# Completion signalling for the opening feature loads split between the Sync and Activation queues

A Trainium2 kernel in raw Bass, reviewed for correctness before it was run.

## The reference

~~~python
import numpy as np
import jax
import jax.numpy as jnp
def _softmax(x, axis=-1):
    return jax.nn.softmax(x, axis=axis)
def _gelu(x):
    return jax.nn.gelu(x, approximate=True)
def _silu(x):
    return jax.nn.silu(x)
def _sigmoid(x):
    return jax.nn.sigmoid(x)
def _layernorm(x, axis=-1, eps=1e-05):
    m = jnp.mean(x, axis=axis, keepdims=True)
    v = jnp.var(x, axis=axis, keepdims=True)
    return (x - m) / jnp.sqrt(v + eps)
def _scatter_add(tgt, idx, src, axis=0):
    return tgt.at[idx].add(src)
def _segment_sum(src, seg, n):
    return jax.ops.segment_sum(src, seg, n)
kernel_name = 'mk_rec_standalone_d1_rec_r8_2b2dd8'
def setup_inputs(seed: int=0):
    np.random.seed(seed)
    _w = jnp.asarray
    def _rec_inputs():
        import jax
        import jax.numpy as jnp
        _rk = jax.random.key(seed)
        r_features = jax.random.uniform(jax.random.fold_in(_rk, 1), (1024, 2, 5128), jnp.float32, 0.0, 1)
        r_stm = 0.00782532 + 1.00527 * jax.random.normal(jax.random.fold_in(_rk, 2), (1024, 2, 1), jnp.float32)
        return (r_features, r_stm)
    r_features, r_stm = _rec_inputs()
    def _L0_rec_setup():
        import jax, jax.numpy as jnp
        import numpy as np
        B, P, NUM_FEATURES, M = (512, 2, 5128, 512)
        key = jax.random.key(seed)
        ks = jax.random.split(key, 8)
        return {'features': jax.random.uniform(ks[0], (B, P, NUM_FEATURES), dtype=jnp.float32), 'stm': jax.random.normal(ks[1], (B, P, 1), dtype=jnp.float32), 'W_ft': jax.random.normal(ks[2], (M, NUM_FEATURES), dtype=jnp.float32) * 0.01, 'b_ft': jax.random.normal(ks[3], (M,), dtype=jnp.float32) * 0.01, 'W1': jax.random.normal(ks[4], (32, 2 * M), dtype=jnp.float32) * 0.05, 'b1': jax.random.normal(ks[5], (32,), dtype=jnp.float32) * 0.05, 'W2': jax.random.normal(ks[6], (1, 32), dtype=jnp.float32) * 0.1, 'b2': jax.random.normal(ks[7], (1,), dtype=jnp.float32) * 0.1}
    _L0_rec_all = _L0_rec_setup()
    _L0_rec_in = {k: v for k, v in _L0_rec_all.items() if k in ('W_ft', 'b_ft', 'W1', 'b1', 'W2', 'b2')}
    del _L0_rec_all
    return {'r_features': r_features, 'r_stm': r_stm, 'L0_rec_W_ft': _L0_rec_in['W_ft'], 'L0_rec_b_ft': _L0_rec_in['b_ft'], 'L0_rec_W1': _L0_rec_in['W1'], 'L0_rec_b1': _L0_rec_in['b1'], 'L0_rec_W2': _L0_rec_in['W2'], 'L0_rec_b2': _L0_rec_in['b2']}
def reference(r_features, r_stm, L0_rec_W_ft, L0_rec_b_ft, L0_rec_W1, L0_rec_b1, L0_rec_W2, L0_rec_b2):
    import jax
    import jax.numpy as jnp
    def _L0_rec_ref(features, stm, W_ft, b_ft, W1, b1, W2, b2):
        import jax, jax.numpy as jnp
        import numpy as np
        B, P, NUM_FEATURES, M = (512, 2, 5128, 512)
        w = jnp.einsum('bpf,mf->bpm', features, W_ft) + b_ft
        accumulator = stm * w
        l1_x = jnp.clip(accumulator, 0.0, 1.0).reshape(features.shape[0], -1)
        l2_x = jnp.clip(l1_x @ W1.T + b1, 0.0, 1.0)
        return l2_x @ W2.T + b2
    y = _L0_rec_ref(r_features, r_stm, L0_rec_W_ft, L0_rec_b_ft, L0_rec_W1, L0_rec_b1, L0_rec_W2, L0_rec_b2)
    return y
_drawn_inputs = setup_inputs
def setup_inputs(seed=0):
    import zlib
    import numpy as np
    out = dict(_drawn_inputs(seed))
    spreads = {}
    factors = {'L0_rec_b_ft': 2.797}
    for name, (base, spread) in spreads.items():
        noise = np.random.default_rng([zlib.crc32(name.encode()), seed]).standard_normal(out[name].shape)
        drawn = base * np.exp(spread * noise) if base else spread * noise
        out[name] = jnp.asarray(drawn.astype(out[name].dtype))
    for name, factor in factors.items():
        out[name] = (out[name] * factor).astype(out[name].dtype)
    return out
~~~

## The kernel before

This version failed with a semaphore race:

~~~text
SemaphoreRace: Activation (I-402) waits for semaphore $130 open_x_late >= 16, which can be met by Activation (I-395) (incremented it to 16) and also by Activation (I-396) (incremented it to 32): on hardware the wait may pass after either.
~~~

~~~python
from contextlib import ExitStack
import concourse.bass as bass
from concourse import mybir
F32 = mybir.dt.float32
F32R = mybir.dt.float32r
ALU = mybir.AluOpType
ACT = mybir.ActivationFunctionType
P = 128
BANK = 512
SHARE = 320
HALF = 256
WARM_UP = 15
K_PAIRS = 20
COLS = 1024
MH = 256
PASSES = 3
STEPS = PASSES * K_PAIRS + K_PAIRS // 2
STAGED = 4
OPEN = 12
RAW = 6
RAW_HOME = 4
HI = 3
OPEN_HALVES = ((0, 0), (1, 0), (2, 0), (0, 1), (3, 0), (1, 1), (2, 1), (3, 1)) + tuple(
    (g, pos) for g in range(STAGED, OPEN) for pos in range(2))
TURN = 2 * K_PAIRS
LATE_S2 = STAGED
CLOSING = ((0, 0, 0, BANK), (1, 1, 0, BANK), (2, 2, 0, BANK), (3, 3, 0, HALF), (3, 4, HALF, BANK))
HALVES = (((0, 0, 0), (1, 1, 4)), ((1, 1, 0), (0, 0, 4)), ((1, 0, 0), (0, 1, 4)), ((0, 0, 0), (1, 1, 0)))
def pass_of(g):
    f = min(g // K_PAIRS, PASSES)
    return f, g - f * K_PAIRS
def feature_net(nc, head, x_p, w_p, x_rest, w_rest, stm, b_ft, w1_t, b1, w2_t, b2, out):
    L1 = w1_t.shape[2]
    Q = P // L1
    QB = BANK // Q
    M = 2 * MH
    UT = M // P
    PERSP = COLS // BANK
    KT1 = PERSP * UT
    R = 8
    ctx = ExitStack()
    with ctx:
        base = (nc.sbuf_base + 63) // 64 * 64
        place = [base]
        def sb(name, shape, dt=F32, at=None):
            nbytes = 4
            for n in shape[1:]:
                nbytes *= n
            offset = place[0] if at is None else at
            if at is None:
                place[0] += (nbytes + 63) // 64 * 64
            return nc.alloc_sbuf_tensor_at(name, shape, dt, offset=offset)
        def sem(name):
            return ctx.enter_context(nc.semaphore(name))
        CST = 2 * RAW_HOME
        TST = CST + 4
        KEPT = 2 * RAW
        OUT = TST + 8
        xs_at = place[0]
        xs = sb("xs", [P, TST + K_PAIRS, COLS])
        x_lo = [sb("x_lo_home", [P, CST, COLS], F32R, at=xs_at),
                sb("x_lo_early", [P, 4, COLS], F32R, at=xs_at + 4 * CST * COLS),
                sb("x_lo_late", [P, 4, COLS], F32R, at=xs_at + 4 * TST * COLS)]
        ws_at = place[0]
        ws = sb("ws", [P, KEPT + K_PAIRS, MH])
        w_lo = sb("w_lo", [P, RAW, 2, MH], F32R, at=ws_at)
        x_hi = sb("x_hi", [P, HI, 2, COLS], F32R)
        w_hi = sb("w_hi", [P, HI, 2, MH], F32R)
        c_at = place[0]
        c_early = sb("c_early", [P, 2, 2 * COLS])
        c_late = sb("c_late", [P, 2, 2 * COLS], at=xs_at + 4 * CST * COLS)
        c_all = [c_early[:, 0, :], c_early[:, 1, :], c_late[:, 0, :], c_late[:, 1, :]]
        open_x = sb("open_x", [P, STAGED, COLS], at=c_at)
        head_in = sb("head_in", [P, BANK + MH], at=c_at + 4 * (STAGED * COLS - BANK))
        xr_raw = sb("xr_raw", [P, 2, COLS], at=c_at)
        wr_raw = sb("wr_raw", [P, 2, MH], at=c_at + 8 * COLS)
        xr_low = sb("xr_low", [P, 2, COLS], F32R, at=c_at)
        wr_low = sb("wr_low", [P, 2, MH], F32R, at=c_at + 8 * COLS)
        xr_at = place[0]
        xr = sb("xr", [P, 2, COLS], F32R)
        open_w = sb("open_w", [P, STAGED, MH], at=xr_at)
        wr = sb("wr", [P, 2, MH], F32R)
        stm_at = xs_at + 4 * (TST + 4) * COLS
        stm_all = sb("stm_all", [P, 2, COLS], at=stm_at)
        hid = sb("hid", [P, 2, QB], at=stm_at + 8 * COLS)
        res = sb("res", [Q, 2, QB], at=stm_at + 9 * COLS)
        b_ft_col = sb("b_ft_col", [P, UT])
        w1_sb = sb("w1_sb", [P, KT1, L1])
        b1_col = sb("b1_col", [P, 1])
        zero = sb("zero", [P, QB])
        w2_diag = sb("w2_diag", [P, Q])
        b2_col = sb("b2_col", [Q, 1])
        idle = sb("idle", [P, BANK // 2], mybir.dt.bfloat16)
        sums = ctx.enter_context(nc.psum_tensor("sums", [P, 8, BANK], F32))
        x_loaded = [sem(f"x_loaded{j}") for j in range(RAW)]
        w_loaded = [sem(f"w_loaded{j}") for j in range(RAW)]
        t_loaded = [sem(f"t_loaded{j}") for j in range(RAW)]
        s_loaded = [sem(f"s_loaded{j}") for j in range(RAW)]
        open_w_loaded = [sem(f"open_w_loaded{j}") for j in range(STAGED)]
        head_in_loaded = [sem(f"head_in_loaded{j}") for j in range(2)]
        open_x_late = sem("open_x_late")
        open_x_loaded = [sem(f"open_x_loaded{j}") for j in range(STAGED)]
        open_hi = sem("open_hi")
        open_lo = sem("open_lo")
        share_hi = sem("share_hi")
        a_done = sem("a_done")
        x_sum = sem("x_sum")
        w_sum = sem("w_sum")
        s_kept = sem("s_kept")
        x_hi_ready = sem("x_hi_ready")
        w_hi_ready = sem("w_hi_ready")
        x_lo_ready = sem("x_lo_ready")
        w_lo_ready = sem("w_lo_ready")
        step_done = sem("step_done")
        bank_full = sem("bank_full")
        drained = sem("drained")
        seeded = sem("seeded")
        half_moved = sem("half_moved")
        idle_zeroed = sem("idle_zeroed")
        rest_loaded = sem("rest_loaded")
        rest_hi = sem("rest_hi")
        rest_low = sem("rest_low")
        rest_ready = sem("rest_ready")
        rest_full = sem("rest_full")
        const_zeroed = sem("const_zeroed")
        zero_built = sem("zero_built")
        b_loaded = sem("b_loaded")
        head_loaded = sem("head_loaded")
        stm_loaded = sem("stm_loaded")
        c_sum = sem("c_sum")
        act_ready = sem("act_ready")
        last_sum = sem("last_sum")
        l1_seeded = sem("l1_seeded")
        l1_summed = sem("l1_summed")
        hid_ready = sem("hid_ready")
        l2_full = sem("l2_full")
        res_ready = sem("res_ready")
        stored = sem("stored")
        REST_DMAS = P // (2 * R) + Q
        HEAD_DMAS = 1 + 3 * Q
        def slot(g):
            return g % RAW if g < TURN else (g - TURN) % RAW
        def raw_x(g):
            n = slot(g)
            if n < RAW_HOME:
                return 2 * n
            return (CST if g < TURN else TST) + 2 * (n - RAW_HOME)
        def raw_w(g):
            return 2 * slot(g)
        def x_pair(g):
            f, k = pass_of(g)
            i = raw_x(g)
            j = TST + k if f < 2 else i + 1
            return xs[:, i:j + 1:j - i, :]
        def low_x(g):
            n = slot(g)
            if n < RAW_HOME:
                return x_lo[0][:, 2 * n:2 * n + 2, :]
            n = 2 * (n - RAW_HOME)
            return x_lo[1 if g < TURN else 2][:, n:n + 2, :]
        def w_pair(g):
            f, k = pass_of(g)
            i = raw_w(g)
            j = KEPT + k if f == 1 else i + 1
            return ws[:, i:j + 1:j - i, :]
        def loads_x(g):
            f, _ = pass_of(g)
            return 0 if g < STAGED else 2 if f == PASSES else 1
        def loads_w(g):
            f, _ = pass_of(g)
            return 2 if f == PASSES else 1
        def x_count(g):
            return 16 * sum(loads_x(i) for i in range(g + 1) if slot(i) == slot(g))
        def w_count(g):
            return 16 * sum(loads_w(i) for i in range(g + 1) if slot(i) == slot(g))
        def t_count(k):
            return 16 * (k // RAW + 1)
        def later(g):
            return g - OPEN + 1
        def pieces(g, pos):
            if pos == 0 and g < 2 or pos == 1 and g < STAGED:
                return (0, BANK), (BANK, COLS)
            return ((0, COLS),)
        def halves_before(n):
            return sum(1 + len(pieces(*half)) for half in OPEN_HALVES[:n])
        def open_b11(g, a, b):
            if g:
                return open_x[:, STAGED - 1 - g, a:b]
            return head_in[:, a:b] if b <= BANK else open_x[:, STAGED - 1, a - BANK:b - BANK]
        def open_a11(g):
            return open_w[:, g, :] if g else head_in[:, BANK:]
        def highs_before(n):
            return halves_before(n) - 1
        def x_sums(g):
            return g + 1 + min(g + 1, STAGED)
        def kept_count(g):
            f, k = pass_of(g)
            if f == 0:
                return max(g + 1 - LATE_S2, 0)
            return K_PAIRS - LATE_S2 + k + 1 if f == 1 and k < LATE_S2 else K_PAIRS
        block = ctx.enter_context(nc.Block())
        @block.sync
        def _(sp):
            sp.dma_start(head_in[0:P // 2, :], head[0:P // 2, :]).then_inc(head_in_loaded[0], 16)
            sp.dma_start(open_x[0:P // 2, STAGED - 1, 0:BANK], x_p[0, 0:P // 2, 0, BANK:COLS])\
                .then_inc(open_x_loaded[0], 16)
            sp.dma_start(open_w[:, 1, :], w_p[1, :, 0, :]).then_inc(open_w_loaded[1], 16)
            for g, pos in OPEN_HALVES[1:2 * STAGED]:
                if pos == 0:
                    if g > 1:
                        sp.dma_start(open_w[:, g, :], w_p[g, :, 0, :]).then_inc(open_w_loaded[g], 16)
                    rows = P // 2 if g == 1 else P
                    sp.dma_start(open_x[0:rows, STAGED - 1 - g, :], x_p[g, 0:rows, 0, :])\
                        .then_inc(open_x_loaded[g], 16)
                else:
                    sp.dma_start(ws[:, raw_w(g) + 1, :], w_p[g, :, 1, :]).then_inc(w_loaded[g], 16)
                    sp.dma_start(ws[:, KEPT + g, :], w_p[g, :, 2, :]).then_inc(s_loaded[g], 16)
                    sp.dma_start(xs[:, TST + g, :], x_p[g, :, 1, :]).then_inc(t_loaded[g], 16)
            for g in range(STAGED, STEPS):
                f, k = pass_of(g)
                if g in (TURN + RAW_HOME, TURN + RAW_HOME + 1):
                    sp.wait_ge(x_sum, x_sums(TURN + 2 * (g - TURN - RAW_HOME) + 1))
                elif TURN <= g < TURN + RAW_HOME:
                    sp.wait_ge(step_done, g - RAW_HOME + 1)
                elif g >= RAW:
                    sp.wait_ge(step_done, g - RAW + 1)
                i, j, n = raw_w(g), raw_x(g), slot(g)
                if f == 0:
                    sp.dma_start(ws[:, i:i + 2, :], w_p[k, :, 0:2, :]).then_inc(w_loaded[n], 16)
                    sp.dma_start(ws[:, KEPT + k, :], w_p[k, :, 2, :]).then_inc(s_loaded[n], 16)
                    sp.dma_start(xs[:, j, :], x_p[k, :, 0, :]).then_inc(x_loaded[n], 16)
                    sp.dma_start(xs[:, TST + k, :], x_p[k, :, 1, :]).then_inc(t_loaded[n], 16)
                elif f == 1:
                    sp.dma_start(ws[:, i:i + 2, :], w_p[k, :, 0:2, :]).then_inc(w_loaded[n], 16)
                    sp.dma_start(xs[:, j:j + 2, :], x_p[k, :, 1:3, :]).then_inc(x_loaded[n], 16)
                elif f == 2:
                    sp.dma_start(ws[:, i:i + 2, :], w_p[k, :, 2:4, :]).then_inc(w_loaded[n], 16)
                    sp.dma_start(xs[:, j:j + 2, :], x_p[k, :, 2:4, :]).then_inc(x_loaded[n], 16)
                else:
                    for pos in range(2):
                        sp.dma_start(ws[:, i + pos, :], w_p[2 * k + pos, :, 3, :]).then_inc(w_loaded[n], 16)
                        sp.dma_start(xs[:, j + pos, :], x_p[2 * k + pos, :, 3, :]).then_inc(x_loaded[n], 16)
                if g == TURN + 10:
                    sp.wait_ge(x_sum, x_sums(TURN + 5))
                    sp.dma_start(stm_all[:, :, :].rearrange("p h n -> p (h n)"),
                                 stm.rearrange("(a n) -> a n", a=1).broadcast_to([P, 2 * COLS]))\
                        .then_inc(stm_loaded, 16)
            for n, h in enumerate((1, 0)):
                sp.wait_ge(res_ready, n + 1)
                sp.dma_start(out.rearrange("(h q n) -> h q n", h=2, q=Q)[h], res[:, h, :]).then_inc(stored, 16)
            sp.wait_ge(stored, 32)
        @block.gpsimd
        def _(pool):
            pool.memset(zero[:, :], 0.0).then_inc(zero_built, 1)
            pool.memset(w2_diag[:, :], 0.0).then_inc(const_zeroed, 1)
            pool.wait_ge(step_done, 9)
            pool.dma_start(b_ft_col[:, :], b_ft).then_inc(b_loaded, 16)
            pool.dma_start(xr_raw[:, :, :], x_rest).then_inc(rest_loaded, 16)
            pool.dma_start(wr_raw[:, :, :], w_rest).then_inc(rest_loaded, 16)
            pool.dma_start(w1_sb[:, :, :], w1_t).then_inc(head_loaded, 16)
            pool.wait_ge(const_zeroed, 1)
            for q in range(Q):
                pool.dma_start(b1_col[q * L1:(q + 1) * L1, :], b1).then_inc(head_loaded, 16)
                pool.dma_start(w2_diag[q * L1:(q + 1) * L1, q:q + 1], w2_t).then_inc(head_loaded, 16)
                pool.dma_start(b2_col[q:q + 1, :], b2).then_inc(head_loaded, 16)
            pool.wait_ge(rest_low, 1)
            for q in range(2 * R, P, 4 * R):
                pool.dma_start(wr[q:q + 2 * R, :, :].bitcast(F32), wr_low[q:q + 2 * R, :, :].bitcast(F32))\
                    .then_inc(rest_ready, 16)
            pool.wait_ge(rest_low, 2)
            for q in range(R, P, 2 * R):
                pool.dma_start(xr[q:q + R, :, :].bitcast(F32), xr_low[q:q + R, :, :].bitcast(F32))\
                    .then_inc(rest_ready, 16)
        @block.scalar
        def _(sc):
            def open_half(n, g, pos):
                if g >= HI:
                    sc.wait_ge(step_done if pos else a_done, g - HI + 1)
                if (g, pos) == (0, 0):
                    for j in range(2):
                        sc.wait_ge(head_in_loaded[j], 16)
                    nc.scalar.activation(x_hi[:, 0, 0, 0:SHARE], open_b11(0, 0, SHARE), ACT.Copy).then_inc(open_hi, 1)
                    sc.wait_ge(open_x_loaded[0], 16)
                    sc.wait_ge(open_x_late, 16)
                    nc.scalar.activation(x_hi[:, 0, 0, BANK:COLS], open_b11(0, BANK, COLS), ACT.Copy)\
                        .then_inc(open_hi, 1)
                elif pos == 0 and g < STAGED:
                    sc.wait_ge(open_w_loaded[g], 16)
                    nc.scalar.activation(w_hi[:, g % HI, 0, :], open_a11(g), ACT.Copy).then_inc(open_hi, 1)
                    sc.wait_ge(open_x_loaded[g], 16)
                    if g == 1:
                        sc.wait_ge(open_x_late, 32)
                    for a, b in pieces(g, 0):
                        nc.scalar.activation(x_hi[:, g % HI, 0, a:b], open_b11(g, a, b), ACT.Copy).then_inc(open_hi, 1)
                elif pos == 0:
                    sc.wait_ge(w_loaded[slot(g)], w_count(g))
                    nc.scalar.activation(w_hi[:, g % HI, 0, :], ws[:, raw_w(g), :], ACT.Copy).then_inc(open_hi, 1)
                    sc.wait_ge(x_loaded[slot(g)], x_count(g))
                    nc.scalar.activation(x_hi[:, g % HI, 0, :], xs[:, raw_x(g), :], ACT.Copy).then_inc(open_hi, 1)
                else:
                    sc.wait_ge(w_sum, g + 1)
                    nc.scalar.activation(w_hi[:, g % HI, 1, :], ws[:, raw_w(g) + 1, :], ACT.Copy)\
                        .then_inc(open_hi, 1)
                    parts = pieces(g, 1)
                    for i, (a, b) in enumerate(parts):
                        sc.wait_ge(x_sum, x_sums(g) - len(parts) + i + 1)
                        nc.scalar.activation(x_hi[:, g % HI, 1, a:b], xs[:, TST + g, a:b], ACT.Copy)\
                            .then_inc(open_hi, 1)
            def round_step(g):
                f, k = pass_of(g)
                sc.wait_ge(step_done, g - HI + 1)
                if f < PASSES:
                    sc.wait_ge(w_sum, g + 1)
                    if f == 1 and k < LATE_S2:
                        sc.wait_ge(s_kept, kept_count(g))
                else:
                    sc.wait_ge(w_loaded[slot(g)], w_count(g))
                nc.scalar.activation(w_hi[:, g % HI, :, :], w_pair(g), ACT.Copy).then_inc(w_hi_ready, 1)
                if f < PASSES:
                    sc.wait_ge(x_sum, x_sums(g))
                else:
                    sc.wait_ge(x_loaded[slot(g)], x_count(g))
                nc.scalar.activation(x_hi[:, g % HI, :, :], x_pair(g), ACT.Copy).then_inc(x_hi_ready, 1)
            def seed(b):
                sc.wait_ge(drained, 16 + b + 1)
                nc.scalar.activation(sums[:, b, :], c_all[0][:, b * BANK:(b + 1) * BANK], ACT.Identity,
                                     bias=b_ft_col[:, b // 2:b // 2 + 1]).then_inc(seeded, 1)
            def seed_again(b):
                sc.wait_ge(c_sum, 4)
                sc.wait_ge(drained, 16 + b + 1)
                nc.scalar.activation(sums[:, b, :], c_all[3][:, (b - 4) * BANK:(b - 3) * BANK], ACT.Copy)\
                    .then_inc(seeded, 1)
            def drain(f, banks=range(8)):
                for b in banks:
                    if b < 7:
                        sc.wait_ge(bank_full, 7 * f + b + 1)
                    else:
                        sc.wait_ge(step_done, K_PAIRS * (f + 1))
                    half, n = divmod(b, 4)
                    src = sums[:, b, :]
                    cols = slice(n * BANK, (n + 1) * BANK)
                    if f == 0:
                        nc.scalar.activation(c_all[half][:, cols], src, ACT.Copy).then_inc(drained, 1)
                    elif f == 1:
                        bias = b_ft_col[:, 2 + n // 2:3 + n // 2]
                        if half == 0:
                            nc.scalar.activation(c_all[2][:, cols], src, ACT.Copy).then_inc(drained, 1)
                        else:
                            nc.scalar.activation(c_all[3][:, cols], src, ACT.Identity, bias=bias)\
                                .then_inc(drained, 1)
                    else:
                        m = 2 * half + n // 2
                        to = xs[:, OUT + 2 * half + n // 2, (n % 2) * BANK:(n % 2 + 1) * BANK]
                        nc.scalar.activation(to, src, ACT.Identity, bias=b_ft_col[:, m:m + 1])\
                            .then_inc(drained, 1)
                        if 2 <= b <= 3:
                            seed(b - 2)
                        if b == 3:
                            seed(2)
                            seed(3)
            sc.dma_start(head_in[P // 2:P, :], head[P // 2:P, :]).then_inc(head_in_loaded[1], 16)
            sc.dma_start(open_x[P // 2:P, STAGED - 1, 0:BANK], x_p[0, P // 2:P, 0, BANK:COLS])\
                .then_inc(open_x_late, 16)
            sc.dma_start(open_x[P // 2:P, STAGED - 2, :], x_p[1, P // 2:P, 0, :]).then_inc(open_x_late, 16)
            for n, (g, pos) in enumerate(OPEN_HALVES):
                open_half(n, g, pos)
            for g in range(OPEN, STEPS):
                if g == 14:
                    sc.wait_ge(rest_loaded, 16 * 2)
                    nc.scalar.activation(wr[:, :, :], wr_raw[:, :, :], ACT.Copy).then_inc(rest_hi, 1)
                if g == 15:
                    nc.scalar.activation(xr[:, :, :], xr_raw[:, :, :], ACT.Copy).then_inc(rest_hi, 1)
                if g == K_PAIRS + 2:
                    sc.wait_ge(rest_ready, 16 * REST_DMAS)
                    drain(0)
                if g == TURN + 2:
                    sc.wait_ge(b_loaded, 16)
                    drain(1)
                if g == 3 * K_PAIRS + 1:
                    drain(2, range(4))
                if g == 3 * K_PAIRS + 2:
                    drain(2, range(4, 8))
                if g == 3 * K_PAIRS + 5:
                    for b in range(4, 8):
                        seed_again(b)
                round_step(g)
            sc.wait_ge(head_loaded, 16 * HEAD_DMAS)
            sc.wait_ge(zero_built, 1)
            sc.wait_ge(c_sum, 14)
            for n in range(2):
                nc.scalar.activation(sums[:, 6 + n, 0:QB], zero[:, :], ACT.Identity,
                                     bias=b1_col[:, 0:1]).then_inc(l1_seeded, 1)
            sc.wait_ge(step_done, STEPS - 2)
            nc.scalar.activation(sums[:, 4, HALF:BANK], sums[:, 3, HALF:BANK], ACT.Copy).then_inc(half_moved, 1)
        @block.vector
        def _(dve):
            def open_low(n, g, pos):
                before = highs_before(n)
                if pos == 0 and g < STAGED:
                    w_src = open_a11(g)
                else:
                    w_src = ws[:, raw_w(g) + pos, :]
                if n == 0:
                    dve.wait_ge(share_hi, 1)
                else:
                    dve.wait_ge(open_hi, before + 1)
                nc.vector.tensor_tensor(w_lo[:, slot(g), pos, :], w_src, w_hi[:, g % HI, pos, :].bitcast(F32),
                                        ALU.subtract).then_inc(open_lo, 1)
                if n == 0:
                    dve.wait_ge(share_hi, 2)
                for i, (a, b) in enumerate(pieces(g, pos)):
                    dve.wait_ge(open_hi, before + 2 + i)
                    if pos == 0 and g < STAGED:
                        x_src = open_b11(g, a, b)
                    else:
                        x_src = xs[:, TST + g if pos else raw_x(g), a:b]
                    nc.vector.tensor_tensor(low_x(g)[:, pos, a:b], x_src,
                                            x_hi[:, g % HI, pos, a:b].bitcast(F32), ALU.subtract)\
                        .then_inc(open_lo, 1)
            def sums_of(g):
                f, k = pass_of(g)
                i, j, n = raw_w(g), raw_x(g), slot(g)
                staged = g < STAGED
                dve.wait_ge(w_loaded[n], w_count(g))
                if f == 0:
                    if 0 < g < STAGED:
                        dve.wait_ge(open_w_loaded[g], 16)
                    dve.wait_ge(s_loaded[n], t_count(k))
                    nc.vector.tensor_tensor(ws[:, i + 1, :], ws[:, i + 1, :], ws[:, KEPT + k, :], ALU.add)\
                        .then_inc(w_sum, 1)
                    dve.wait_ge(t_loaded[n], t_count(k))
                    if staged:
                        dve.wait_ge(open_x_loaded[g], 16)
                        if g < 2:
                            dve.wait_ge(open_x_late, 32)
                    else:
                        dve.wait_ge(x_loaded[n], x_count(g))
                    for a, b in pieces(g, 1):
                        b11 = open_b11(g, a, b) if staged else xs[:, j, a:b]
                        nc.vector.tensor_tensor(xs[:, TST + k, a:b], xs[:, TST + k, a:b], b11, ALU.subtract).then_inc(x_sum, 1)
                    if k >= LATE_S2:
                        dve.wait_ge(w_sum, g + 1)
                        nc.vector.tensor_tensor(ws[:, KEPT + k, :], ws[:, i + 1, :], ws[:, i, :], ALU.subtract)\
                            .then_inc(s_kept, 1)
                elif f == 1:
                    nc.vector.tensor_tensor(ws[:, i, :], ws[:, i, :], ws[:, i + 1, :], ALU.subtract)\
                        .then_inc(w_sum, 1)
                    if k < LATE_S2:
                        dve.wait_ge(w_sum, g + 1)
                        nc.vector.tensor_tensor(ws[:, KEPT + k, :], ws[:, KEPT + k, :], ws[:, i, :], ALU.subtract)\
                            .then_inc(s_kept, 1)
                    dve.wait_ge(x_loaded[n], x_count(g))
                    nc.vector.tensor_tensor(x_pair(g), xs[:, j + 1:j + 2, :].broadcast_to([P, 2, COLS]),
                                            x_pair(g), ALU.subtract).then_inc(x_sum, 1)
                elif f == 2:
                    dve.wait_ge(s_kept, K_PAIRS)
                    nc.vector.tensor_tensor(ws[:, i + 1, :], ws[:, i + 1, :], ws[:, KEPT + k, :], ALU.subtract)\
                        .then_inc(w_sum, 1)
                    dve.wait_ge(x_loaded[n], x_count(g))
                    nc.vector.tensor_tensor(xs[:, j + 1, :], xs[:, j + 1, :], xs[:, TST + k, :], ALU.subtract)\
                        .then_inc(x_sum, 1)
            def low_step(g):
                dve.wait_ge(s_kept, kept_count(g))
                dve.wait_ge(w_hi_ready, later(g))
                nc.vector.tensor_tensor(w_lo[:, slot(g), :, :], w_pair(g),
                                        w_hi[:, g % HI, :, :].bitcast(F32), ALU.subtract).then_inc(w_lo_ready, 1)
                dve.wait_ge(x_hi_ready, later(g))
                nc.vector.tensor_tensor(low_x(g), x_pair(g),
                                        x_hi[:, g % HI, :, :].bitcast(F32), ALU.subtract).then_inc(x_lo_ready, 1)
            def combine(block_, m, other, after):
                cols = slice(m * COLS, (m + 1) * COLS)
                dve.wait_ge(drained, after)
                nc.vector.tensor_tensor(c_all[block_][:, cols], c_all[block_][:, cols], other, ALU.add)\
                    .then_inc(c_sum, 1)
            def scale(block_, h, m, src, summed):
                cols = slice(m * COLS, (m + 1) * COLS)
                dve.wait_ge(stm_loaded, 16)
                dve.wait_ge(c_sum, summed)
                nc.vector.tensor_tensor(c_all[block_][:, cols], src, stm_all[:, h, :], ALU.mult)\
                    .then_inc(c_sum, 1)
            def clip(block_, summed):
                dve.wait_ge(c_sum, summed)
                nc.vector.tensor_scalar(c_all[block_][:, :], c_all[block_][:, :], 0.0, 1.0, ALU.max, ALU.min)\
                    .then_inc(act_ready, 1)
            def hidden(n, h):
                dve.wait_ge(l1_summed, n + 1)
                nc.vector.tensor_scalar(hid[:, h, :], sums[:, 6 + n, 0:QB], 0.0, 1.0,
                                        ALU.max, ALU.min).then_inc(hid_ready, 1)
            def result(n, h):
                dve.wait_ge(head_loaded, 16 * HEAD_DMAS)
                dve.wait_ge(l2_full, n + 1)
                nc.vector.tensor_scalar(res[:, h, :], sums[0:Q, 4 + n, 0:QB],
                                        b2_col[:, 0:1], None, ALU.add).then_inc(res_ready, 1)
            nc.vector.memset(idle[:, :], 0.0).then_inc(idle_zeroed, 1)
            for j in range(2):
                dve.wait_ge(head_in_loaded[j], 16)
            nc.vector.tensor_copy(w_hi[:, 0, 0, :], open_a11(0)).then_inc(share_hi, 1)
            nc.vector.tensor_copy(x_hi[:, 0, 0, SHARE:BANK], open_b11(0, SHARE, BANK)).then_inc(share_hi, 1)
            for n, (g, pos) in enumerate(OPEN_HALVES):
                if pos if g < STAGED else not pos:
                    sums_of(g)
                open_low(n, g, pos)
            sums_of(OPEN)
            fourth = PASSES * K_PAIRS
            for g in range(OPEN, STEPS):
                low_first = TURN - 1 <= g < TURN + 3
                if low_first:
                    low_step(g)
                if g + 1 < STEPS:
                    sums_of(g + 1)
                if not low_first:
                    low_step(g)
                if g == 14:
                    dve.wait_ge(rest_hi, 1)
                    nc.vector.tensor_tensor(wr_low[:, :, :], wr_raw[:, :, :], wr[:, :, :].bitcast(F32),
                                            ALU.subtract).then_inc(rest_low, 1)
                if g == 15:
                    dve.wait_ge(rest_hi, 2)
                    nc.vector.tensor_tensor(xr_low[:, :, :], xr_raw[:, :, :], xr[:, :, :].bitcast(F32),
                                            ALU.subtract).then_inc(rest_low, 1)
                for m in range(2):
                    cols = slice(m * COLS, (m + 1) * COLS)
                    if g == TURN + 5 + m:
                        combine(3, m, c_all[2][:, cols], 16)
                    if g == TURN + 8 + m:
                        dve.wait_ge(c_sum, m + 1)
                        combine(3, m, c_all[1][:, cols], 16)
                    if g == fourth:
                        combine(1, m, xs[:, OUT + m, :], 20)
                    if g == fourth + 1:
                        scale(1, 1, m, c_all[1][:, cols], m + 5)
                    if g == fourth + 3:
                        combine(2, m, xs[:, OUT + 2 + m, :], 24)
                    if g == fourth + 4:
                        scale(2, 0, m, c_all[2][:, cols], m + 9)
                if g == fourth + 2:
                    clip(1, 8)
                if g == fourth + 5:
                    clip(2, 12)
                    dve.wait_ge(rest_full, 1)
                    for m in range(2):
                        scale(3, 1, m, sums[:, 4 + 2 * m:6 + 2 * m, :].rearrange("p b n -> p (b n)"), 12)
                if g == fourth + 6:
                    clip(3, 14)
            hidden(0, 1)
            for n, (b, src, lo, hi) in enumerate(CLOSING):
                cols = slice(b * BANK + lo, b * BANK + hi)
                dve.wait_ge(bank_full, 7 * PASSES + n + 1)
                nc.vector.scalar_tensor_tensor(out=c_all[0][:, cols], in0=sums[:, src, lo:hi], scalar=1.0,
                                               in1=stm_all[:, 0, (b % 2) * BANK + lo:(b % 2) * BANK + hi],
                                               op0=ALU.mult, op1=ALU.mult).then_inc(last_sum, 1)
                dve.wait_ge(last_sum, n + 1)
                nc.vector.tensor_scalar(c_all[0][:, cols], c_all[0][:, cols], 0.0, 1.0, ALU.max, ALU.min)\
                    .then_inc(act_ready, 1)
            hidden(1, 0)
            result(0, 1)
            result(1, 0)
        @block.tensor
        def _(pe):
            def product(bank, w, x, m, c, start, stop=False):
                return nc.tensor.matmul(sums[:, bank, :], w[:, m * P:(m + 1) * P], x[:, c * BANK:(c + 1) * BANK],
                                        start=start, stop=stop, skip_group_check=True)
            def operands(g, wpos, xpos):
                return (w_hi[:, g % HI, wpos, :], w_lo[:, slot(g), wpos, :],
                        x_hi[:, g % HI, xpos, :], low_x(g)[:, xpos, :])
            def open_products(n, g, pos):
                before = halves_before(n)
                rounded = highs_before(n)
                _, _, bank = HALVES[0][pos]
                wh, wl, xh, xl = operands(g, pos, pos)
                split = len(pieces(g, pos)) > 1
                groups = ((0,), (1,)) if split else ((0, 1),)
                if n == 0:
                    pe.wait_ge(share_hi, 2)
                for i, cs in enumerate(groups):
                    pe.wait_ge(open_hi, rounded + 2 + i)
                    for c in cs:
                        for m in range(2):
                            product(bank + m * 2 + c, wh, xh, m, c, g == 0)
                    pe.wait_ge(open_lo, before + 1)
                    for m in range(2):
                        for c in cs:
                            product(bank + m * 2 + c, wl, xh, m, c, False)
                    pe.wait_ge(open_lo, before + 2 + i)
                    for c in cs:
                        for m in range(2):
                            mm = product(bank + m * 2 + c, wh, xl, m, c, False)
                mm.then_inc(step_done if pos else a_done, 1)
            def step(g):
                f, k = pass_of(g)
                last = g == STEPS - 1 or (f < PASSES and k == K_PAIRS - 1)
                for n, (wpos, xpos, bank) in enumerate(HALVES[f]):
                    wh, wl, xh, xl = operands(g, wpos, xpos)
                    first = k == 0 and (n == 0 or f < PASSES)
                    start = first and (f == 0 or (f == 1 and bank == 4))
                    if n == 0:
                        pe.wait_ge(w_hi_ready, later(g))
                        pe.wait_ge(x_hi_ready, later(g))
                        if last:
                            pe.wait_ge(w_lo_ready, later(g))
                            pe.wait_ge(x_lo_ready, later(g))
                    for m in range(2):
                        for c in range(PERSP):
                            b = bank + m * 2 + c
                            if first:
                                if f < PASSES:
                                    pe.wait_ge(drained, 8 * (f - 1) + b + 1)
                                else:
                                    pe.wait_ge(seeded, b + 1)
                            product(b, wh, xh, m, c, start)
                            if last and f < PASSES:
                                product(b, wh, xl, m, c, False)
                                mm = product(b, wl, xh, m, c, False, stop=True)
                                if not (n == 1 and m == 1 and c == PERSP - 1):
                                    mm.then_inc(bank_full, 1)
                        if last and f < PASSES:
                            continue
                        if n == 0 and m == 0 and not last:
                            pe.wait_ge(w_lo_ready, later(g))
                            pe.wait_ge(x_lo_ready, later(g))
                        for c in range(PERSP):
                            product(bank + m * 2 + c, wh, xl, m, c, False)
                        for c in range(PERSP):
                            mm = product(bank + m * 2 + c, wl, xh, m, c, False)
                mm.then_inc(step_done, 1)
            def closing():
                pe.wait_ge(w_lo_ready, later(STEPS - 1))
                pe.wait_ge(x_lo_ready, later(STEPS - 1))
                for n, (b, dst, lo, hi) in enumerate(CLOSING):
                    m, c = divmod(b, PERSP)
                    if b == 3:
                        pe.wait_ge(half_moved, 1)
                    for g in (STEPS - 2, STEPS - 1):
                        for pos in range(2):
                            wh, wl, xh, xl = operands(g, pos, pos)
                            for w, x in ((wh, xh), (wh, xl), (wl, xh)):
                                mm = nc.tensor.matmul(sums[:, dst, lo:hi], w[:, m * P:(m + 1) * P],
                                                      x[:, c * BANK + lo:c * BANK + hi], start=False,
                                                      stop=g == STEPS - 1 and pos == 1, skip_group_check=True)
                    mm.then_inc(bank_full, 1)
                first_layer(1, 2, 3)
                for n, (b, _, lo, hi) in enumerate(CLOSING):
                    pe.wait_ge(act_ready, 3 + n + 1)
                    mm = first_layer(1, 0, b, lo // QB, hi // QB)
                mm.then_inc(l1_summed, 1)
                second_layer(0, 1)
                second_layer(1, 0)
            def rest_rows(bank, w_block, h):
                for m in range(2):
                    for c in range(PERSP):
                        q = 32 * (m * 2 + c)
                        mm = nc.tensor.matmul(sums[:, bank + m * 2 + c, :],
                                              wr[q:q + 32, w_block, m * P:(m + 1) * P],
                                              xr[q:q + 32, h, c * BANK:(c + 1) * BANK], start=False, stop=False,
                                              skip_group_check=True)
                return mm
            def first_layer(n, block_, b, q_from=0, q_to=Q):
                m, c = divmod(b, PERSP)
                k = c * UT + 2 * (block_ // 2) + m
                for q in range(q_from, q_to):
                    mm = nc.tensor.matmul(sums[q * L1:(q + 1) * L1, 6 + n, 0:QB], w1_sb[:, k, :],
                                          c_all[block_][:, b * BANK + q * QB:b * BANK + (q + 1) * QB],
                                          start=False, stop=b == 3 and block_ in (0, 3),
                                          skip_group_check=True)
                return mm
            def second_layer(n, h):
                pe.wait_ge(hid_ready, n + 1)
                nc.tensor.matmul(sums[0:Q, 4 + n, 0:QB], w2_diag[:, :], hid[:, h, :],
                                 start=True, stop=True).then_inc(l2_full, 1)
            pe.wait_ge(idle_zeroed, 1)
            for _ in range(WARM_UP):
                nc.tensor.matmul(sums[:, 7, 0:BANK // 2], idle[:, 0:P], idle[:, :], start=True, stop=True)
            for n, (g, pos) in enumerate(OPEN_HALVES):
                open_products(n, g, pos)
            for g in range(OPEN, STEPS - 2):
                step(g)
                if g == TURN + 9:
                    pe.wait_ge(rest_ready, 16 * REST_DMAS)
                    rest_rows(0, 0, 1)
                    rest_rows(4, 1, 0)
                if g == PASSES * K_PAIRS + 3:
                    pe.wait_ge(seeded, 8)
                    rest_rows(4, 1, 1).then_inc(rest_full, 1)
                    rest_rows(0, 0, 0)
            pe.wait_ge(head_loaded, 16 * HEAD_DMAS)
            pe.wait_ge(l1_seeded, 2)
            pe.wait_ge(act_ready, 3)
            for b in range(4):
                first_layer(0, 1, b)
            for b in range(4):
                mm = first_layer(0, 3, b)
            mm.then_inc(l1_summed, 1)
            for b in range(3):
                first_layer(1, 2, b)
            closing()
def kernel(**inputs):
    import numpy as np
    import concourse.bacc as bacc
    from concourse.bass_utils import run_bass_kernel_spmd
    arr = {k: np.asarray(v) for k, v in inputs.items()}
    x = arr["r_features"]
    w = arr["L0_rec_W_ft"]
    B, PERSP, F = x.shape
    half = B // 2
    full = 2 * K_PAIRS * P
    x_t = x.reshape(2, half, PERSP, F).transpose(3, 0, 2, 1).reshape(F, 2, PERSP * half)
    x_k = x_t[:full].reshape(K_PAIRS, 2, P, 2, COLS)
    x_p = np.stack([x_k[:, 0, :, 0], x_k[:, 0, :, 1], x_k[:, 1, :, 1], x_k[:, 1, :, 0]], axis=2)
    w_k = w.T[:full].reshape(K_PAIRS, 2, P, 2, MH)
    w_p = np.stack([w_k[:, 0, :, 0], w_k[:, 0, :, 1], w_k[:, 1, :, 1], w_k[:, 1, :, 0]], axis=2)
    rest = F - full
    x_rest = np.ascontiguousarray(np.tile(x_t[full:], (P // rest, 1, 1)))
    w_rest = np.ascontiguousarray(np.tile(w.T[full:].reshape(rest, 2, MH), (P // rest, 1, 1)))
    laid_out = {
        "head": np.concatenate([x_p[0, :, 0, :BANK], w_p[0, :, 0, :]], axis=1),
        "x_p": np.ascontiguousarray(x_p),
        "w_p": np.ascontiguousarray(w_p),
        "x_rest": x_rest,
        "w_rest": w_rest,
        "stm": np.ascontiguousarray(
            arr["r_stm"].reshape(2, half, PERSP).transpose(0, 2, 1)).reshape(-1),
        "b_ft": np.ascontiguousarray(arr["L0_rec_b_ft"].reshape(-1, 128).T),
        "w1_t": np.ascontiguousarray(arr["L0_rec_W1"].T.reshape(-1, 128, 32).transpose(1, 0, 2)),
        "b1": arr["L0_rec_b1"].reshape(-1, 1),
        "w2_t": np.ascontiguousarray(arr["L0_rec_W2"].T),
        "b2": arr["L0_rec_b2"].reshape(1, 1),
    }
    nc = bacc.Bacc("TRN2", target_bir_lowering=False, num_devices=1, dynamic_dma_scratch_size=4096)
    args = [nc.dram_tensor(k, a.shape, mybir.dt.from_np(a.dtype), kind="ExternalInput").ap()
            for k, a in laid_out.items()]
    out = nc.dram_tensor("out", (B,), F32, kind="ExternalOutput").ap()
    feature_net(nc, *args, out)
    r = run_bass_kernel_spmd(nc, [laid_out], core_ids=[0])
    return r.results[0]["out"].reshape(B, 1)
~~~

## The change

The kernel splits its first feature loads by partition half: Sync brings rows 0 to 63 and Activation issues the DMAs for rows 64 to 127. This keeps the time to the first matmul short. The change gives each of the two late `open_x` halves on the Activation queue its own semaphore. Each consumer on the Scalar and Vector engines then waits for exactly the half it reads, while the rest of the pipeline keeps its schedule.

~~~diff
--- before.py
+++ after.py
@@ -97,9 +97,9 @@
         t_loaded = [sem(f"t_loaded{j}") for j in range(RAW)]
         s_loaded = [sem(f"s_loaded{j}") for j in range(RAW)]
         open_w_loaded = [sem(f"open_w_loaded{j}") for j in range(STAGED)]
         head_in_loaded = [sem(f"head_in_loaded{j}") for j in range(2)]
-        open_x_late = sem("open_x_late")
+        open_x_late = [sem(f"open_x_late{j}") for j in range(2)]
         open_x_loaded = [sem(f"open_x_loaded{j}") for j in range(STAGED)]
         open_hi = sem("open_hi")
         open_lo = sem("open_lo")
         share_hi = sem("share_hi")
@@ -280,17 +280,17 @@
                     for j in range(2):
                         sc.wait_ge(head_in_loaded[j], 16)
                     nc.scalar.activation(x_hi[:, 0, 0, 0:SHARE], open_b11(0, 0, SHARE), ACT.Copy).then_inc(open_hi, 1)
                     sc.wait_ge(open_x_loaded[0], 16)
-                    sc.wait_ge(open_x_late, 16)
+                    sc.wait_ge(open_x_late[0], 16)
                     nc.scalar.activation(x_hi[:, 0, 0, BANK:COLS], open_b11(0, BANK, COLS), ACT.Copy)\
                         .then_inc(open_hi, 1)
                 elif pos == 0 and g < STAGED:
                     sc.wait_ge(open_w_loaded[g], 16)
                     nc.scalar.activation(w_hi[:, g % HI, 0, :], open_a11(g), ACT.Copy).then_inc(open_hi, 1)
                     sc.wait_ge(open_x_loaded[g], 16)
                     if g == 1:
-                        sc.wait_ge(open_x_late, 32)
+                        sc.wait_ge(open_x_late[1], 16)
                     for a, b in pieces(g, 0):
                         nc.scalar.activation(x_hi[:, g % HI, 0, a:b], open_b11(g, a, b), ACT.Copy).then_inc(open_hi, 1)
                 elif pos == 0:
                     sc.wait_ge(w_loaded[slot(g)], w_count(g))
@@ -359,10 +359,10 @@
                             seed(2)
                             seed(3)
             sc.dma_start(head_in[P // 2:P, :], head[P // 2:P, :]).then_inc(head_in_loaded[1], 16)
             sc.dma_start(open_x[P // 2:P, STAGED - 1, 0:BANK], x_p[0, P // 2:P, 0, BANK:COLS])\
-                .then_inc(open_x_late, 16)
-            sc.dma_start(open_x[P // 2:P, STAGED - 2, :], x_p[1, P // 2:P, 0, :]).then_inc(open_x_late, 16)
+                .then_inc(open_x_late[0], 16)
+            sc.dma_start(open_x[P // 2:P, STAGED - 2, :], x_p[1, P // 2:P, 0, :]).then_inc(open_x_late[1], 16)
             for n, (g, pos) in enumerate(OPEN_HALVES):
                 open_half(n, g, pos)
             for g in range(OPEN, STEPS):
                 if g == 14:
@@ -431,9 +431,9 @@
                     dve.wait_ge(t_loaded[n], t_count(k))
                     if staged:
                         dve.wait_ge(open_x_loaded[g], 16)
                         if g < 2:
-                            dve.wait_ge(open_x_late, 32)
+                            dve.wait_ge(open_x_late[g], 16)
                     else:
                         dve.wait_ge(x_loaded[n], x_count(g))
                     for a, b in pieces(g, 1):
                         b11 = open_b11(g, a, b) if staged else xs[:, j, a:b]
~~~

## The check

The check is the build for the chip, then a run in the instruction-level simulator with its race detector on. The run must end, and the outputs must be finite and agree with the reference within bounds. The ways it can end:

A. it passes
B. a data race: two accesses to the same memory (SBUF, PSUM or DRAM) that nothing orders, a PSUM bank conflict among them
C. a semaphore race: a wait that different increments can meet, or an increment or clear that is not ordered with a wait and can change what the wait sees
D. deadlock or hang: instructions wait on each other for ever, whether the build finds the cycle, the simulator stops, or the run times out
E. NaN or inf turns up in an output or on the way
F. wrong values: finite, but they differ from the reference by more than the check allows
G. a read of memory that was never written or still holds another tile's data, or an access out of bounds
H. the build refuses the kernel: no space, an operand or instruction that the hardware rules do not allow, or a check of the builder such as low-precision accumulation
I. the chip stops the program with an error

## The review, before the run

**The changed semaphores.** `open_x_late[0]` has one increment, from the DMA into `open_x[P // 2:P, STAGED - 1, 0:BANK]`. `open_x_late[1]` has one, from the DMA into `open_x[P // 2:P, STAGED - 2, :]`. All four waits ask for 16:
- Scalar half (0,0) waits on index 0.
- Scalar half (1,0) waits on index 1.
- `sums_of(0)` and `sums_of(1)` wait on `open_x_late[g]`.

No use of the bare name or of 32 remains. The Trainium skill's DMA page says that two transfers in flight on one semaphore can fill each other's count. One semaphore per transfer closes that.

**Does each wait cover its bytes?** `open_b11(0, 512, 1024)` reads `open_x[:, 3, 0:512]`. Rows 0–63 come under `open_x_loaded[0]` and rows 64–127 under `open_x_late[0]`. `open_b11(1, ..)` reads `open_x[:, 2, :]`, under `open_x_loaded[1]` and `open_x_late[1]`.

The old Vector wait of 32 in `sums_of(0)` also covered g=1, but `sums_of(0)` reads only g=0 data. `open_low` for (0,0) and (1,0) has no DMA wait for these rows. It waits on `open_hi`, which Scalar raises only after its own DMA waits, so the order is transitive.

**Overlaid memory.** `head_in` starts at element 3584 of the `open_x` area. It covers `open_x[:, 3, 512:1024]` and `open_w[:, 0, :]`, and neither is loaded separately, so the four head and g=0 DMAs are disjoint. Later `xr_raw` and `wr_raw` land on `open_x` planes 0, 1 and half of 2. Pool first waits `step_done` 9, and all staged readers finish by 4. `xr` overwrites `open_w` at g=15, after waits on `step_done` of at least 12.

**Opening counts.** (0,0) gives 2 Scalar increments of `open_hi` and 2 Vector increments of `share_hi`. `highs_before(1)` = 3 − 1 = 2, which matches. (1,0) gives one weight and two pieces, so 3. `x_sums(0)` = 2 and `x_sums(3)` = 8, matching two pieces per staged step; `x_sums(4)` = 9.

**Other DMA semaphores.**
- `head_in_loaded`, `open_w_loaded` and `open_x_loaded` take at most one DMA per index.
- `rest_loaded` (2 DMAs), `rest_ready` (4 + 8 = 12), `head_loaded` (1 + 3·4 = 13) and `stored` (2) are waited only at their totals.
- The `x_loaded`, `w_loaded`, `s_loaded` and `t_loaded` rings refill after `step_done >= g - RAW + 1`. That follows every waiter of the earlier trip.
- At the turn, g=40 to 43 wait `step_done` 37 to 40 for slots last used by 36 to 39. Steps 44 and 45 wait `x_sum`, which implies `step_done` of at least 38 through Scalar's round of step 40. Slots 4 and 5 last served 34 and 35.
- Pass four puts two DMAs on one ring semaphore, but consumers wait for both.

**Deadlock.** Scalar's (0,1) needs `w_sum` 1 from Vector. Vector reaches it after `open_low` of (2,0), which needs only earlier Scalar work. Scalar's (3,0) needs `a_done` 1, from PE's first half. No cycle appears. The new waits in place of 32 only shorten dependencies.

**PSUM.** The warm-up uses bank 7 before PE restarts it at (0,1). At the end, Vector drains bank `src` after `bank_full` while PE writes the next bank. `half_moved` guards banks 3 and 4. `second_layer(0, 1)` reuses bank 4 after `act_ready` 8.

**Build and numerics.** Tiles total about 219 KiB, and the diff allocates no SBUF. One more semaphore keeps the count below the 256 on the core, of which some are reserved. Arithmetic is unchanged.

**Least trusted place.** For g=4 to 11, `open_low(g, 0)` overwrites `ws[:, raw_w(g)]` and `xs[:, raw_x(g)]` in place. `sums_of(g)` has just read them on the same engine. Its wait is on `open_hi`, not on `s_kept` or `x_sum`, while `low_step` does wait on `s_kept`. This is a write after a read on Vector, in program order. The hazard the skill's VectorE page measures is read-after-write, and those cases here all have semaphore waits. The early stop of the previous run could have hidden a complaint here.

A 86%, B 5%, C 3%, D 1%, E 1%, F 2%, G 1%, H 1%, I 0%.

Forecast: A

## The result

The version passed the check. It also gave the right result on a Trainium2 chip.

## Why

**The changed pair.** The race message names two increments that could meet one wait: the value 16 from I-395 and the value 32 from I-396. In the earlier code only two DMAs incremented `open_x_late`, and only `sc.wait_ge(open_x_late, 16)` asked for 16. Both loads could be in flight together, so a count of 16 did not say which one had landed. The Trainium skill's "DMA: Bandwidth & Descriptors" page gives the mechanism: each participating engine adds to the semaphore separately, so parts of two transfers can fill one count.

Now `open_x_late[0]` and `open_x_late[1]` each have one DMA, and every wait asks for 16, the final value. The diff changes nothing else and the check passes. These two runs therefore decide that the shared semaphore was what stopped the earlier version.

**Each wait covers the bytes read.** Scalar half (0, 0) reads `open_x[:, 3, 0:512]`. Sync's `open_x_loaded[0]` covers rows 0 to 63 and `open_x_late[0]` covers rows 64 to 127. Half (1, 0) reads plane 2 under `open_x_loaded[1]` and `open_x_late[1]`.

Swapping the two indices on Scalar would make half (0, 0) wait for a DMA whose rows it does not read (not run). A leftover 32 would wait for a value that neither semaphore reaches (not run).

**The Vector engine.** `sums_of(0)` used to wait for 32 and now, of the pair, waits only for `open_x_late[0]`. It reads only trip 0's data, so nothing is lost. `open_low` has no DMA wait for these rows. It waits on `open_hi`, which Scalar raises only after its own DMA waits.

In `OPEN_HALVES`, `open_low` for (0, 0) and (1, 0) comes before (0, 1) and (1, 1), where `sums_of(0)` and `sums_of(1)` run. The Vector waits on `open_x_late[g]` therefore repeat an order that already exists.

**Semaphores still shared by several DMAs.** Waits on `rest_loaded`, `rest_ready`, `head_loaded` and `stored` ask only for the total: 2, 12, 13 and 2 DMAs times 16. In the last pass two loads share `x_loaded[n]` or `w_loaded[n]`, and consumers wait for both. Refills follow `step_done`, directly or, for g=44 and 45, through `x_sum`. The passing run shows that the detector accepts these.

**Overlaid memory.** `xr_raw` and `wr_raw` land on `open_x` only after `pool.wait_ge(step_done, 9)`. `step_done` reaches 4 once the staged halves are consumed. `xr` replaces `open_w` at g=15, after `round_step(14)` has waited for `step_done` 12.

**In-place rewrites on Vector.** For g=4 to 11, `open_low(g, 0)` overwrites the raw planes that `sums_of(g)` has just read. This is a write after a read on one engine, in program order. The detector reported nothing there, and the chip's result was right.

**Values.** Several sums start from data that Scalar writes into PSUM, in `seed`, `seed_again`, the bias fill of banks 6 and 7 and the `half_moved` copy into bank 4. The matmuls that follow use `start=False`. The skill's "PSUM — Partial Sum Buffer" page says such a matmul adds only where a written-bit is set. Earlier full-width matmuls set those bits in all eight banks, and no later `start=True` clears them before use. A stray `start=True` in that stretch would drop the seed (not run).

**Not settled.** The earlier run printed no output values, so its arithmetic was never shown to be right. No run leaves out a single wait, so the runs do not show which of the remaining waits are needed.

## On a chip

A simulator pass leaves open whether real DMA completion times change the result; here one chip run also gave the right result. The DMA page of the Trainium skill is the basis for this risk, and one good run does not measure the margin over other timings.

## The review in hindsight

The forecast of A was right. The deciding step was checking that each DMA has its own semaphore and counting the waits: "No use of the bare name or of 32 remains." The review then matched each wait to the rows that `open_b11` reads. It also checked that narrowing `sums_of(0)` from 32 to one half lost no needed order. Its walk through the other multi-DMA semaphores mattered, because a second wait of the same kind could have been the next failure.

There is a real flaw. "Arithmetic is unchanged" was offered as the check on numerics, but the earlier version had stopped on the race and no correct output of it was shown. The Scalar-written PSUM seeds followed by `start=False` matmuls needed their own argument about written-bits, and the review gave none. The code supports one: the full-width matmuls before the seeds leave the bits set.

The place it trusted least was the in-place rewrite by `open_low`, and the passing run reported nothing there.

## What to carry to other kernels

When several DMAs in flight increment one semaphore, wait only for the total, or give each DMA its own semaphore if a consumer needs one of them early. After splitting a semaphore, recount every wait against its new final value and match each wait to the exact rows and columns its consumer reads. Then check the other semaphores that several DMAs share for a wait on a partial count. If the earlier version stopped before its outputs were compared, check the values afresh, including any PSUM seed that `start=False` matmuls build on.
